# A change to a kernel

A Trainium2 kernel in raw Bass. Each change is traced through the code before it is run; then its result is given, and at the end why.

## The inputs

From the reference program:

~~~python
kernel_name = 'mk_prb_d1_jaxref_r8_3470d4'
~~~

The reference program's inputs, by name, type and shape:

~~~text
L0_attn_inputs: float32 [4, 1024, 128]
L0_attn_Wq: float32 [128, 128]
L0_attn_bq: float32 [128]
L0_attn_Wk: float32 [128, 128]
L0_attn_bk: float32 [128]
L0_attn_Wv: float32 [128, 128]
L0_attn_bv: float32 [128]
L0_attn_Wo: float32 [128, 128]
L0_attn_bo: float32 [128]
L0_ffn_w_gate: float32 [352, 128]
L0_ffn_w_up: float32 [352, 128]
L0_ffn_w_down: float32 [128, 352]
~~~

## The kernel

This version passes the check below. Parts that the changes do not touch are left out, as marked.

~~~python
from contextlib import ExitStack
import concourse.bass as bass
from concourse import mybir
F32 = mybir.dt.float32
BF16 = mybir.dt.bfloat16
I32 = mybir.dt.int32
ALU = mybir.AluOpType
ACT = mybir.ActivationFunctionType
AX = mybir.AxisListType
P = 128
B, S, E = 4, 1024, 128
H = 16
D = E // H
I = 352
NT = B * S // P
GT = 4
NG = B * S // (GT * P)
GW = GT * P
QUADS = H // 4
KT = S // P
HALF = S // 2
UNITS = 2 * KT
NU = B * QUADS * UNITS
BLK = 16
IC = [(0, 128), (128, 128), (256, I - 256)]
LN_EPS = 1e-5
LN_TILES = [slice(0, KT), slice(KT, NT)]
SCALE = float(D) ** -0.5
SLOPES = [2.0 ** (-8.0 * (h + 1) / H) for h in range(H)]
ROUND = 1.5 * 2.0 ** 22
EXP_BITS = 0x7F800000
TWO_ONES = 1 + (0x3F80 / 2 ** 23)
Q_PART = [0, 0, 0, 1, 1, 2]
K_PART = [0, 1, 2, 0, 1, 0]
C = len(Q_PART)
HROWS = D * C
ROW_BIAS = HROWS
ROW_MAX = ROW_BIAS + 3
ROW_END = ROW_MAX + 2
XROWS = P // 2
assert len(K_PART) == C and ROW_END <= XROWS
W_GATE, W_UP, W_DOWN = 0, 3 * P, 6 * P
W_END = 6 * P + I
PW = 2 * P
JOB_0 = W_END + 2 * PW
PI = 2 * I
NP = NT // 2
QKV_IN = 16 * 6
W_IN = 16 * 7
X_LOADS = 4
PARTS_IN = 16 * 6
GATHERED = 16 * 4
BIAS_IN = 16 * 2
MAX_IN = 16 * 2
LEAD = 22
CHUNKS = 2 * B * QUADS * UNITS
HALVES = 2 * B * QUADS
FFN_FIRST, FFN_LAST = 6, 229
AT_END = ("turn", "pvT")
IN_DVE_RING = ("pvT", "bvo")
def turn_unit(m):
    return (16 * m + 15 - LEAD) // 2 + 1
def chunk(pos):
    m, c = divmod(pos, 16)
    n, half = divmod(m, 2)
    x, g, qt = c % 2, c // 8, c // 2 % 4
    return m, n // QUADS, n % QUADS, half, x, g, qt
def unit_of(U):
    n, u = divmod(U, UNITS)
    return n // QUADS, n % QUADS, u // KT, u % KT
HEAD = tuple((x, g) for x in ((LEAD + 1) % 2, LEAD % 2) for g in range(2))
LAST = (CHUNKS - LEAD) // 2
RINGED = LAST + 1
TAIL_BANKS = 5
def head(U, j):
    return HEAD[j] if U < LAST else HEAD[2 * (j % 2) + j // 2]
FROM_XT = {("gate", 0): 1, ("gate", 1): 3, ("up", 0): 10, ("up", 1): 11, ("hT", 0): 21, ("hT", 1): 27,
           ("down", 0): 28, ("down", 1): 29}
ROUNDED = 13
def norm_unit(b):
    return 1 if b == 1 else 60 * b - 59
def parts_unit(g):
    return 60 * (g // 2 - 1) + 16 + 15 * (g % 2)
def plan():
    at, busy = {}, set()
    def put(first, *job):
        place = job[0] in AT_END
        while (first, place) in busy:
            first += 1
        busy.add((first, place))
        at[job] = first
        return first
    for U, job in enumerate(("bvo", "gT", "uT", "dT")):
        put(U, job)
    for m in range(HALVES):
        if m >= LEAD // 16:
            put(turn_unit(m), "turn", m)
        put(KT * (m + 1) + (2 if m + 1 < HALVES else 1), "pvT", m)
    for p in range(NP):
        start = FFN_FIRST + (FFN_LAST - FFN_FIRST) * p // (NP - 1)
        U = put(start, "xT", p)
        for kind in ("gate", "up", "hT", "down"):
            if kind == "hT":
                U += ROUNDED - 1
            for t in range(2):
                U = put(max(U + 1, start + FROM_XT[kind, t]), kind, p, t)
    for b in range(1, B):
        for g in (2 * b, 2 * b + 1):
            U = norm_unit(b) + 1 + 4 * (g % 2)
            for name in ("xnT", "q", "k"):
                U = put(U + 1, name, g)
            assert U < parts_unit(g)
            put(max(U, QUADS * UNITS * (b - 1) + 2) + 1, "v", g)
    U = 0
    for hb in range(2 * B):
        U = put(max(U, at["pvT", hb // 2 * 8 + 6 + hb % 2], at["down", 2 * hb + 1, 1] - 1) + 1, "ctxT", hb)
        for i in range(2):
            U = put(max(U, at["down", 2 * hb + 1, 1]) + 1 + i, "wo", hb, i)
    return at
AT = plan()
JOBS = {}
for _job, _unit in AT.items():
    JOBS.setdefault(_unit, []).append(_job)
def middle(U):
    return [job for job in JOBS.get(U, ()) if job[0] not in AT_END]
def end(U):
    return [job for job in JOBS.get(U, ()) if job[0] in AT_END]
def rings():
    act, dve = {}, {}
    def to_act(*key):
        act[key] = len(act)
    def to_dve(*key):
        dve[key] = len(dve)
    for g in range(2):
        for name in ("xnT", "q", "k", "v"):
            to_act(name, g)
    for pos in range(LEAD):
        to_dve("max", pos)
        if pos == 17:
            to_act("turn", 0)
    def to_ring(job):
        (to_dve if job[0] in IN_DVE_RING else to_act)(*job)
    for U in range(NU + 2 * KT):
        for i in range(2):
            if LEAD + 2 * U + i < CHUNKS:
                to_dve("max", LEAD + 2 * U + i)
            for j in (2 * i, 2 * i + 1):
                if U < NU:
                    to_act("exp", U, j)
            for job in middle(U) if i == 0 else ():
                to_ring(job)
        for job in end(U):
            to_ring(job)
    return act, dve
ST, MX = rings()
def attn_ffn(nc, x, wq, bq, wk, bk, wv, bv, wo, bo, wg, wu, wd, out):
    with ExitStack() as ctx:
        def sb(name, shape, dt):
            return ctx.enter_context(nc.sbuf_tensor(name, shape, dt))
        def psum(name, shape, dt):
            return ctx.enter_context(nc.psum_tensor(name, shape, dt))
        def sem(name):
            return ctx.enter_context(nc.semaphore(name))
# ... lines 164 to 191 left out
        q_rows = nc.dram_tensor("q_rows", [P, C, B * S], BF16, kind="Internal").ap()
        k_rows = nc.dram_tensor("k_rows", [P, C, B * S], BF16, kind="Internal").ap()
        bias_rows = nc.dram_tensor("bias_rows", [H, 3, S], BF16, kind="Internal").ap()
        m_rows = [nc.dram_tensor(f"m_rows{i}", [2, 2, 2, 4, P], BF16, kind="Internal").ap() for i in range(2)]
# ... lines 196 to 210 left out
        hid = sb("hid", [P, PI], F32)
        down_s = sb("down_s", [P, PW], F32)
        hq = sb("hq", [P, 2, 3 * P], F32)
        hqT = [sb(f"hqT{i}", [P, 3 * P], F32) for i in range(2)]
        zb = sb("zb", [P, JOB_0], F32)
        mb = sb("mb", [P, JOB_0], F32)
        am, scn, inv, sc = (sb(n, [P, JOB_0 // BLK], F32) for n in ("am", "scn", "inv", "sc"))
        dist, bias_f = probs[1][0:H, 0:2, :], probs[1][0:H, 2:4, :]
        dist, bias_f = (a.rearrange("h t s -> h (t s)") for a in (dist, bias_f))
        bias_p = probs[2][0:H, 0:3, :].rearrange("h t s -> h (t s)").bitcast(BF16).rearrange("h (c s) -> h c s", c=3)
        qkv_in = sem("qkv_in")
        w_in = sem("w_in")
        x_in = [sem(f"x_in{i}") for i in range(X_LOADS)]
        ident_ok = sem("ident_ok")
        ident_b_ok = sem("ident_b_ok")
        dist_ok = sem("dist_ok")
        pad_ok = sem("pad_ok")
        ones_ok = sem("ones_ok")
        v_zero_ok = sem("v_zero_ok")
        pool_step = sem("pool_step")
        dve_step = sem("dve_step")
        bias_ok = sem("bias_ok")
        bias_out = sem("bias_out")
        bias_in = [sem(f"bias_in{i}") for i in range(QUADS)]
        var_ok = sem("var_ok")
        std_ok = sem("std_ok")
        bqs_ok = sem("bqs_ok")
        ln_ok = sem("ln_ok")
        xn_ok = sem("xn_ok")
        two_parts_ok = sem("two_parts_ok")
        parts_ok = sem("parts_ok")
        parts_out = [sem(f"parts_out{i}") for i in range(2)]
        gathered = [sem(f"gathered{i}") for i in range(QUADS)]
        parts_max_ok = sem("parts_max_ok")
        m_out = [sem(f"m_out{i}") for i in range(2)]
        m_in = [sem(f"m_in{i}") for i in range(2)]
        st_full = sem("st_full")
        st_free = sem("st_free")
        mx_full = sem("mx_full")
        mx_free = sem("mx_free")
        pv_done = sem("pv_done")
        pv_kept = sem("pv_kept")
        bv_ok = sem("bv_ok")
        bo_ok = sem("bo_ok")
        xb_ok = sem("xb_ok")
        max_abs_ok = sem("max_abs_ok")
        inv_ok = sem("inv_ok")
        hid_ok = sem("hid_ok")
        down_ok = sem("down_ok")
        out_ok = sem("out_ok")
        z_ok = sem("z_ok")
        pow_ok = sem("pow_ok")
        quant_ok = sem("quant_ok")
        stored = [sem(f"stored{i}") for i in range(2)]
        x_tok = x.rearrange("b (t p) e -> (b t) p e", p=P)
        out_tok = out.rearrange("b (t p) e -> (b t) p e", p=P)
        block = ctx.enter_context(nc.Block())
        def blocks(ap):
            return ap.rearrange("p (n k) -> p n k", k=BLK)
        def spread(ap):
            return ap.unsqueeze(2).to_broadcast([ap.shape[0], ap.shape[1], BLK])
        tail = ST["exp", RINGED, 0]
        pvT_slot = MX["pvT", HALVES - 2] % 2
        def bank(*key):
            n = ST[key]
            if n >= tail and (n - tail) % TAIL_BANKS < 2:
                return mx[1 - pvT_slot][:, 512 * ((n - tail) % TAIL_BANKS):][:, 0:512]
            i = (n if n < tail else tail + (n - tail) % TAIL_BANKS - 2) % 3
            return low[:, 512 * i:512 * i + 512]
        def slot(*key):
            return mx[pvT_slot if key == ("pvT", HALVES - 1) else MX[key] % 2]
        def pair_x(p):
            return xn_s[p // 4 % 2][:, p % 4 * PW:(p % 4 + 1) * PW]
        def head_rows(x, end):
            return slice(XROWS * x, XROWS * x + end)
        def job_cols(job):
            return JOB_0 if job == 0 else PI + (PW if job + 1 < NP else 0)
        def x_cols(job):
            first = W_END if job == 0 else PI
            return [(first + i * PW, p) for i, p in enumerate((0, 1) if job == 0 else (job + 1,)) if p < NP]
        @block.sync
        def _(sp):
            for i in range(2):
                sp.sem_inc(stored[i], 16)
            q_flat = q_rows.rearrange("r c s -> (r c) s")
            k_flat = k_rows.rearrange("r c s -> (r c) s")
            def x_load(g):
                sp.dma_start(x_s[:, g * GW:(g + 1) * GW].rearrange("p (t e) -> p t e", e=E),
                             x_tok[g * GT:(g + 1) * GT].rearrange("t p e -> p t e")).then_inc(
                                 x_in[g * X_LOADS // NG], 16)
            for g in range(2):
                x_load(g)
            for dst, src in ((wq_s, wq), (wk_s, wk), (wv_s, wv)):
                sp.dma_start(dst[:], src).then_inc(qkv_in, 16)
            for dst, src in ((bq_s, bq), (bk_s, bk), (bv_s, bv)):
                sp.dma_start(dst[:], src.rearrange("(p a) -> p a", a=1)).then_inc(qkv_in, 16)
            for g in range(2, NG):
                x_load(g)
            for base, w in ((W_GATE, wg), (W_UP, wu)):
                sp.dma_start(w_all[:, base:base + 2 * P].rearrange("p (c k) -> p c k", k=P),
                             w[0:2 * P, :].rearrange("(c p) k -> p c k", p=P)).then_inc(w_in, 16)
                sp.dma_start(w_all[0:IC[2][1], base + 2 * P:base + 3 * P], w[2 * P:I, :]).then_inc(w_in, 16)
            sp.dma_start(w_all[:, W_DOWN:W_DOWN + I], wd).then_inc(w_in, 16)
            sp.dma_start(wo_s[:], wo).then_inc(w_in, 16)
            sp.dma_start(bo_s[:], bo.rearrange("(a e) -> a e", a=1).to_broadcast([P, E])).then_inc(w_in, 16)
            def part_rows(part):
                return slice(*((0, 3), (3, 5), (5, 6))[part])
            def q_part(g, part):
                to = q_rows[:, part_rows(part), g * GW:(g + 1) * GW]
                sp.dma_start(to, qk_p[g % 2][0][:, part:part + 1, :].to_broadcast([P, to.shape[1], GW])).then_inc(
                    parts_out[g % 2], 16)
            def k_parts(g, part):
                to = k_rows[:, part_rows(part), g * GW:(g + 1) * GW]
                sp.dma_start(to, qk_p[g % 2][1][:, 0:to.shape[1], :]).then_inc(parts_out[g % 2], 16)
            def parts_to_dram(g):
                sp.wait_ge(two_parts_ok, g + 1)
                q_part(g, 0)
                q_part(g, 1)
                k_parts(g, 1)
                k_parts(g, 2)
                sp.wait_ge(parts_ok, g + 1)
                q_part(g, 2)
                k_parts(g, 0)
            def gather(b, quad):
                r0, col = 32 * quad * C, b * S
                if b:
                    sp.wait_ge(st_free, ST["exp", ((b - 1) * QUADS + quad + 1) * UNITS - 1, 3] + 1)
                for i in range(2):
                    sp.wait_ge(parts_out[i], (b + 1) * PARTS_IN)
                for to, rows in ((q_op, q_flat), (k_op, k_flat)):
                    for x in range(2):
                        sp.dma_start(to[quad][XROWS * x:XROWS * x + HROWS, :, :],
                                     rows[r0:r0 + 4 * HROWS, col:col + S].rearrange(
                                         "(g x r) s -> x r g s", g=2, x=2)[x]).then_inc(gathered[quad], 16)
            def bias_rows_in(quad):
                for x in range(2):
                    sp.dma_start(k_op[quad][XROWS * x + ROW_BIAS:XROWS * x + ROW_MAX, :, :],
                                 bias_rows[4 * quad:4 * quad + 4].rearrange("(g x) c s -> x c g s", x=2)[x]).then_inc(
                                     bias_in[quad], 16)
            def max_rows(m):
                i, quad, half = m % 2, m // 2 % QUADS, m % 2
                sp.wait_ge(st_free, ST["turn", m] + 1)
                if m >= 2:
                    sp.wait_ge(m_in[i], m // 2 * MAX_IN)
                sp.dma_start(m_rows[i].rearrange("c x g t q -> (c x g t) q"), max_t[i][:]).then_inc(m_out[i], 16)
                sp.wait_ge(m_out[i], (m // 2 + 1) * 16)
                for part in range(2):
                    sp.dma_start(q_op[quad][ROW_MAX + part:P:XROWS, :, half * HALF:(half + 1) * HALF],
                                 m_rows[i][part].rearrange("x g t q -> x g (t q)")).then_inc(m_in[i], 16)
            def store(g, t0, t1):
                i = g % 2
                sp.wait_ge(out_ok, 2 * g + t1 * 2 // GT)
                sp.dma_start(out_tok[g * GT + t0:g * GT + t1].rearrange("t p e -> p t e"),
                             o_s[i][:, t0 * P:t1 * P].rearrange("p (t e) -> p t e", e=E)).then_inc(stored[i], 16)
            sp.wait_ge(bias_ok, 1)
            sp.dma_start(bias_rows, bias_p).then_inc(bias_out, 16)
            sp.wait_ge(ones_ok, 1)
            sp.wait_ge(bias_out, 16)
            for quad in range(QUADS):
                bias_rows_in(quad)
            for g in range(2):
                parts_to_dram(g)
            for quad in range(QUADS):
                gather(0, quad)
            max_rows(0)
            for U in range(NU + 2 * KT):
                for job in JOBS.get(U - 1, ()):
                    if job[0] == "turn":
                        max_rows(job[1])
                for g in range(2, NG):
                    if parts_unit(g) + 6 == U:
                        parts_to_dram(g)
                for b in range(1, B):
                    for quad in range(QUADS):
                        if max(parts_unit(2 * b + 1) + 7, (b - 1) * QUADS * UNITS + (quad + 1) * UNITS + 1) == U:
                            gather(b, quad)
                for job in JOBS.get(U - 3, ()):
                    if job[0] == "wo" and job[2] == 1:
                        if job[1] + 1 < NG:
                            store(job[1], 0, GT)
            for t in (0, GT // 2):
                store(NG - 1, t, t + GT // 2)
            for i in range(2):
                sp.wait_ge(stored[i], 16 + 16 * NG // 2 + 16 * i)
        @block.gpsimd
        def _(pool):
            steps = [0]
            def mark(ins):
                steps[0] += 1
                ins.then_inc(pool_step, 1)
            def settle():
                pool.wait_ge(pool_step, steps[0])
            def link(ins):
                mark(ins)
                settle()
            link(nc.gpsimd.memset(ident[:], 0.0))
            nc.gpsimd.affine_select(out=ident[:], in_=ident[:], compare_op=ALU.not_equal, fill=1.0, base=0,
                                    pattern=[[-1, P]], channel_multiplier=1).then_inc(ident_ok, 1)
            link(nc.gpsimd.memset(slope[:], 0.0))
            for h in range(H):
                link(nc.gpsimd.affine_select(out=slope[:], in_=slope[:], compare_op=ALU.not_equal, fill=SLOPES[h],
                                             base=-h, pattern=[[0, 1]], channel_multiplier=1))
# ... lines 413 to 421 left out
            def last_parts(g):
                i = g % 2
                pool.wait_ge(two_parts_ok, g + 1)
                nc.gpsimd.tensor_tensor(qk_p[i][0][:, 2, :], qk_r[i][0], qk_p[i][0][:, 1, :], ALU.subtract)
                nc.gpsimd.tensor_tensor(qk_p[i][1][:, 2, :], qk_r[i][1], qk_p[i][1][:, 1, :],
                                        ALU.subtract).then_inc(parts_ok, 1)
# ... lines 428 to 431 left out
            pool.wait_ge(ident_ok, 1)
            nc.gpsimd.tensor_scalar(bv_w[:], ident[:], 0.0, bv_s[:, 0:1], ALU.mult, ALU.add).then_inc(bv_ok, 1)
            def scale_to_grid(job):
                pool.wait_ge(inv_ok, job + 1)
                w, values = (W_END, w_all) if job == 0 else (PI, hid)
                mark(nc.gpsimd.tensor_tensor(blocks(zb[:, 0:w]), blocks(values[:]), spread(inv[:, 0:w // BLK]), ALU.mult))
                for c, p in x_cols(job):
                    mark(nc.gpsimd.tensor_tensor(blocks(zb[:, c:c + PW]), blocks(pair_x(p)),
                                                 spread(inv[:, c // BLK:(c + PW) // BLK]), ALU.mult))
                settle()
                pool.sem_inc(z_ok, 1)
            def add_power(job):
                w = job_cols(job)
                z, m = zb[:, 0:w], mb[:, 0:w]
                pool.wait_ge(pow_ok, job + 1)
                link(nc.gpsimd.tensor_scalar(m, m, 1.0, ROUND, ALU.max, ALU.mult))
                link(nc.gpsimd.tensor_tensor(z, z, m, ALU.add))
            def take_power(job):
                w = job_cols(job)
                z, m = zb[:, 0:w], mb[:, 0:w]
                link(nc.gpsimd.tensor_tensor(z, z, m, ALU.subtract))
            def scale_back(job):
                if job == 0:
                    mark(nc.gpsimd.tensor_tensor(blocks(w_all[:]), blocks(zb[:, 0:W_END]), spread(sc[:, 0:W_END // BLK]),
                                                 ALU.mult))
                else:
                    n = PI // BLK
                    if job >= 2:
                        pool.wait_ge(st_full, ST["hT", job - 2, 1] + 1)
                    mark(nc.gpsimd.tensor_tensor(
                        hq[:, :, 0:I].rearrange("p t (n k) -> p t n k", k=BLK),
# ... lines 463 to 472 left out
            def add_bias(b):
                pool.wait_ge(bo_ok, 1)
                for i in range(2):
                    group = x_s[:, b * S + i * GW:b * S + (i + 1) * GW].rearrange("p (t e) -> p t e", e=E)
                    ins = nc.gpsimd.tensor_tensor(group, group, bo_s[:].unsqueeze(1).to_broadcast([P, GT, E]), ALU.add)
                ins.then_inc(xb_ok, 1)
            def normalize(g):
                b, i = g // 2, g % 2
                pool.wait_ge(ln_ok, 2)
                for t in range(GT):
                    c = (i * GT + t) * P
                    ins = nc.gpsimd.tensor_scalar(xn_s[b % 2][:, c:c + P], x_s[:, b * S + c:b * S + c + P],
                                                  rstd[:, g * GT + t:g * GT + t + 1], nmr[:, g * GT + t:g * GT + t + 1],
                                                  ALU.mult, ALU.add)
                ins.then_inc(xn_ok, 1)
            def three_parts(g, j, name):
# ... lines 489 to 500 left out
            def swish(p):
                pool.wait_ge(st_free, ST["gate", p, 1] + 1)
                link(nc.gpsimd.tensor_scalar(tanh_s[:], tanh_s[:], 1.0, None, ALU.add))
                link(nc.gpsimd.tensor_tensor(gate_s[:], tanh_s[:], gate_s[:], ALU.mult))
            def hidden(p, t):
                half = slice(t * I, (t + 1) * I)
                pool.wait_ge(st_free, ST["up", p, t] + 1)
                link(nc.gpsimd.tensor_tensor(hid[:, half], gate_s[:, half], up_s[:, half], ALU.mult))
                pool.sem_inc(hid_ok, 1)
            def add_down(p, t):
                to = x_s[:, p * PW + t * P:p * PW + (t + 1) * P]
                pool.wait_ge(st_free, ST["down", p, t] + 1)
                pool.wait_ge(xb_ok, p // 4 + 1)
                link(nc.gpsimd.tensor_tensor(to, to, down_s[:, t * P:(t + 1) * P], ALU.add))
                pool.sem_inc(down_ok, 1)
            def add_wo(hb, i):
                to = o_s[hb % 2][:, i * PW:(i + 1) * PW]
                pool.wait_ge(st_free, ST["wo", hb, i] + 1)
                nc.gpsimd.tensor_tensor(to, to, x_s[:, hb * GW + i * PW:hb * GW + (i + 1) * PW], ALU.add).then_inc(out_ok, 1)
            def max_parts(m):
                pool.wait_ge(mx_free, MX["max", 16 * m + 15] + 1)
                if m >= 2:
                    pool.wait_ge(st_full, ST["turn", m - 2] + 1)
                link(nc.gpsimd.tensor_copy(neg_parts[m % 2][:, 0:16], neg_max[m % 2][:]))
                link(nc.gpsimd.tensor_tensor(neg_parts[m % 2][:, 16:32], neg_max[m % 2][:], neg_parts[m % 2][:, 0:16],
                                             ALU.subtract))
                pool.sem_inc(parts_max_ok, 1)
# ... lines 528 to 533 left out
            for U in range(NU + 2 * KT):
# ... lines 535 to 540 left out
                for job in JOBS.get(U - 1, ()):
                    if job[0] == "gate" and job[2] == 1:
                        swish(job[1])
                    elif job[0] == "up":
                        hidden(job[1], job[2])
                    elif job[0] == "down":
                        add_down(job[1], job[2])
                    elif job[0] == "wo" and job[1] + 1 < NG:
                        add_wo(job[1], job[2])
                for p in range(NP):
                    up = AT["up", p, 1]
                    if U == up + 5:
                        scale_to_grid(p + 1)
                    if U == up + 7:
                        add_power(p + 1)
                    if U == up + 9:
                        take_power(p + 1)
                    if U == up + 10:
                        scale_back(p + 1)
                for g in range(2, NG):
                    if U == norm_unit(g // 2):
                        normalize(g)
# ... lines 563 to 567 left out
        def _(act):
            def std(part):
                act.wait_ge(var_ok, part + 1)
                ln_part = ln[:, :, LN_TILES[part]]
                nc.scalar.activation(ln_part[:, 1, :], ln_part[:, 0, :], ACT.Sqrt).then_inc(std_ok, 1)
            def full(*key):
                act.wait_ge(st_full, ST[key] + 1)
            def normalize(g):
                for t in range(GT):
                    ins = nc.scalar.activation(xn_s[0][:, (g * GT + t) * P:(g * GT + t + 1) * P],
                                               x_s[:, (g * GT + t) * P:(g * GT + t + 1) * P], ACT.Identity,
                                               scale=rstd[:, g * GT + t:g * GT + t + 1],
                                               bias=nmr[:, g * GT + t:g * GT + t + 1])
                ins.then_inc(xn_ok, 1)
            def keep_xnT(g):
                full("xnT", g)
                if g >= 2:
                    act.wait_ge(st_full, ST["v", g - 2] + 1)
                nc.scalar.copy(xnT_s[g % 2][:], bank("xnT", g)).then_inc(st_free, 1)
            def keep_q(g):
                full("q", g)
                if g >= 2:
                    act.wait_ge(parts_ok, g - 1)
                if g < 2:
                    nc.scalar.activation(qk_p[g][0][:, 0, :], bank("q", g), ACT.Identity, bias=bqs_s[:, 0:1], scale=SCALE)
                nc.scalar.activation(qk_f[g % 2][0][:], bank("q", g), ACT.Identity, bias=bqs_s[:, 0:1],
                                     scale=SCALE).then_inc(st_free, 1)
            def keep_k(g):
                full("k", g)
                if g < 2:
                    nc.scalar.activation(qk_p[g][1][:, 0, :], bank("k", g), ACT.Identity, bias=bk_s[:, 0:1])
                nc.scalar.activation(qk_f[g % 2][1][:], bank("k", g), ACT.Identity, bias=bk_s[:, 0:1]).then_inc(st_free, 1)
            def keep_v(g):
                b, i = g // 2, g % 2
                full("v", g)
                act.wait_ge(v_zero_ok, min(b, 1) + 1)
                if b >= 2:
                    act.wait_ge(pv_done, (b - 1) * QUADS * UNITS)
                nc.scalar.copy(v_op[b % 2][:, i * GT:(i + 1) * GT, :, 0:D].rearrange("p t h d -> p (t h) d"),
                               bank("v", g).rearrange("p (c d) -> p c d", d=D)).then_inc(st_free, 1)
            def exponential(U, j):
                if U < NU:
                    x, g = head(U, j)
                    full("exp", U, j)
                    nc.scalar.activation(probs[U % 3][:, 2 * g + x, :], bank("exp", U, j), ACT.Exp).then_inc(st_free, 1)
            def keep_turn(m):
                full("turn", m)
                if m >= 2:
                    act.wait_ge(m_out[m % 2], m // 2 * 16)
                nc.scalar.copy(max_t[m % 2][:], bank("turn", m)[0:32, 0:64].bitcast(BF16)).then_inc(st_free, 1)
            def job_on_scalar(job):
                kind, p = job[0], job[1] if len(job) > 1 else 0
                if kind == "xT":
                    full("xT", p)
                    if p:
                        act.wait_ge(st_full, ST["up", p - 1, 1] + 1)
                    nc.scalar.copy(xqT[:], bank("xT", p)[:, 0:PW]).then_inc(st_free, 1)
                elif kind == "gate":
                    t = job[2]
                    full("gate", p, t)
                    if p:
                        act.wait_ge(hid_ok, 2 * p)
                    nc.scalar.activation(tanh_s[:, t * I:(t + 1) * I], bank("gate", p, t)[:, 0:I], ACT.Tanh, scale=0.5)
                    nc.scalar.mul(gate_s[:, t * I:(t + 1) * I], bank("gate", p, t)[:, 0:I], 0.5).then_inc(st_free, 1)
                elif kind == "up":
                    t = job[2]
                    full("up", p, t)
                    if p:
                        act.wait_ge(hid_ok, 2 * p)
                    nc.scalar.copy(up_s[:, t * I:(t + 1) * I], bank("up", p, t)[:, 0:I]).then_inc(st_free, 1)
                elif kind == "down":
                    t = job[2]
                    full("down", p, t)
                    if p:
                        act.wait_ge(down_ok, 2 * p - 1 + t)
                    nc.scalar.copy(down_s[:, t * P:(t + 1) * P], bank("down", p, t)[:, 0:P]).then_inc(st_free, 1)
                elif kind == "wo" and p + 1 < NG:
                    i = job[2]
                    full("wo", p, i)
                    act.wait_ge(stored[p % 2], (p // 2 + 1) * 16)
                    nc.scalar.copy(o_s[p % 2][:, i * PW:(i + 1) * PW], bank("wo", p, i)[:, 0:PW]).then_inc(st_free, 1)
                elif kind == "hT":
                    t = job[2]
                    full("hT", p, t)
                    if p:
                        act.wait_ge(st_full, ST["down", p - 1, t] + 1)
                    nc.scalar.copy(hqT[t][:], bank("hT", p, t)[:, 0:3 * P]).then_inc(st_free, 1)
                elif kind == "xnT":
                    keep_xnT(p)
# ... lines 657 to 669 left out
                elif kind in ("gT", "uT"):
                    full(kind)
                    nc.scalar.copy((gT_s if kind == "gT" else uT_s)[:], bank(kind)[:, 0:I]).then_inc(st_free, 1)
                elif kind == "dT":
                    full("dT")
# ... lines 675 to 694 left out
            for U in range(NU + 2 * KT):
                if 3 <= U < NU:
                    act.wait_ge(pv_done, U - 2)
                for j in range(4):
                    exponential(U, j)
                    if j == 0 and U % KT == 1 and KT < U <= NU + 1:
# ... lines 701 to 704 left out
                        nc.scalar.copy(pv_s[:], pv).then_inc(pv_kept, 1)
                    for job in middle(U) if j == 1 else ():
                        job_on_scalar(job)
                for job in end(U):
                    job_on_scalar(job)
        @block.vector
        def _(dve):
            count = [0]
            def mark(ins):
                count[0] += 1
                ins.then_inc(dve_step, 1)
            def settle():
                dve.wait_ge(dve_step, count[0])
            def link(ins):
                mark(ins)
                settle()
            def full(*key):
                dve.wait_ge(mx_full, MX[key] + 1)
            def norm_stats(part):
                tiles = LN_TILES[part]
                for load in range(tiles.start * X_LOADS // NT, tiles.stop * X_LOADS // NT):
                    dve.wait_ge(x_in[load], 16 * NG // X_LOADS)
                    for t in range(load * NT // X_LOADS, (load + 1) * NT // X_LOADS):
                        mark(nc.vector.bn_stats(stats[:, t, :], x_s[:, t * P:(t + 1) * P]))
                settle()
                for t in range(tiles.start, tiles.stop):
                    mark(nc.vector.bn_aggr(mv[:, t, :], stats[:, t, :]))
                settle()
                nc.vector.tensor_scalar(ln[:, 0, tiles], mv[:, tiles, 1], LN_EPS, None, ALU.add).then_inc(var_ok, 1)
            def norm_scale(part):
                tiles = LN_TILES[part]
                var, std, r, w0, w1 = (ln[:, k, tiles] for k in range(5))
                dve.wait_ge(var_ok, part + 1)
                dve.wait_ge(std_ok, part + 1)
                link(nc.vector.reciprocal(r, std))
                link(nc.vector.tensor_tensor(w0, r, r, ALU.mult))
                link(nc.vector.tensor_tensor(w1, w0, var, ALU.mult))
                link(nc.vector.tensor_scalar(w0, w1, -0.5, 1.5, ALU.mult, ALU.add))
                link(nc.vector.tensor_tensor(rstd[:, tiles], w0, r, ALU.mult))
                link(nc.vector.tensor_tensor(w1, mv[:, tiles, 0], rstd[:, tiles], ALU.mult))
                nc.vector.tensor_scalar(nmr[:, tiles], w1, -1.0, None, ALU.mult).then_inc(ln_ok, 1)
            def alibi():
                dve.wait_ge(dist_ok, 1)
                link(nc.vector.tensor_scalar(bias_f, dist, slope[:, 0:1], None, ALU.mult))
                link(nc.vector.tensor_copy(bias_p[:, 0, :], bias_f))
                link(nc.vector.tensor_tensor(dist, bias_f, bias_p[:, 0, :], ALU.subtract))
                link(nc.vector.tensor_copy(bias_p[:, 1, :], dist))
                nc.vector.tensor_tensor(bias_p[:, 2, :], dist, bias_p[:, 1, :], ALU.subtract).then_inc(bias_ok, 1)
            def two_parts(g):
                for j, name in ((0, "q"), (1, "k")):
                    dve.wait_ge(st_free, ST[name, g] + 1)
                    link(nc.vector.tensor_tensor(qk_r[g][j], qk_f[g][j][:], qk_p[g][j][:, 0, :], ALU.subtract))
                    ins = nc.vector.tensor_copy(qk_p[g][j][:, 1, :], qk_r[g][j])
                ins.then_inc(two_parts_ok, 1)
            def weight_maxima():
                dve.wait_ge(w_in, W_IN)
                dve.wait_ge(pad_ok, 2)
                n = W_END // BLK
                mark(nc.vector.tensor_reduce(am[:, 0:n], blocks(w_all[:]), AX.X, ALU.max, apply_absolute_value=True))
            def x_maxima(job):
                for c, p in x_cols(job):
                    dve.wait_ge(xn_ok, p // 2 + 1)
                    mark(nc.vector.tensor_reduce(am[:, c // BLK:(c + PW) // BLK], blocks(pair_x(p)), AX.X, ALU.max,
                                                 apply_absolute_value=True))
            def hidden_maxima(job, t):
                n = I // BLK
                dve.wait_ge(hid_ok, 2 * (job - 1) + t + 1)
                mark(nc.vector.tensor_reduce(am[:, t * n:(t + 1) * n], blocks(hid[:, t * I:(t + 1) * I]), AX.X, ALU.max,
                                             apply_absolute_value=True))
            def block_scales(job):
                n = job_cols(job) // BLK
                settle()
                if job:
                    dve.wait_ge(quant_ok, job)
                mark(nc.vector.tensor_scalar(sc[:, 0:n], am[:, 0:n], 1.0 / 6.0, 1e-12, ALU.mult, ALU.max))
                mark(nc.vector.tensor_scalar(scn[:, 0:n], am[:, 0:n], (1.0 + 2.0 ** -22) / 6.0, 1e-12,
                                             ALU.mult, ALU.max))
            def block_inverses(job):
                n = job_cols(job) // BLK
                settle()
                nc.vector.reciprocal(inv[:, 0:n], scn[:, 0:n]).then_inc(inv_ok, 1)
            def powers(job):
                w = job_cols(job)
                dve.wait_ge(z_ok, job + 1)
                nc.vector.tensor_scalar(mb[:, 0:w].bitcast(I32), zb[:, 0:w].bitcast(I32), EXP_BITS, None,
                                        ALU.bitwise_and).then_inc(pow_ok, 1)
            def reduce_chunk(pos):
                m, b, quad, half, x, g, qt = chunk(pos)
                to = neg_max[m % 2][:, 8 * x + 4 * g + qt:8 * x + 4 * g + qt + 1]
                full("max", pos)
                if pos % 16 == 0 and m >= 2:
                    dve.wait_ge(parts_max_ok, m - 1)
                nc.vector.tensor_reduce(to, slot("max", pos)[:], AX.X, ALU.max, negate=True).then_inc(mx_free, 1)
                if pos == 15:
                    dve.wait_ge(mx_free, MX["max", pos] + 1)
                    link(nc.vector.tensor_copy(neg_parts[m % 2][:, 0:16], neg_max[m % 2][:]))
                    nc.vector.tensor_tensor(neg_parts[m % 2][:, 16:32], neg_max[m % 2][:], neg_parts[m % 2][:, 0:16],
                                            ALU.subtract).then_inc(parts_max_ok, 1)
            def job_on_vector(job):
                kind, p = job[0], job[1] if len(job) > 1 else 0
                if kind == "pvT":
                    b, quad, half = p // 8, p // 2 % QUADS, p % 2
                    full("pvT", p)
                    heads = slot("pvT", p)[:, 0:512].rearrange("p (t h c) -> p t h c", h=4, c=32)
                    if b >= 2 and quad == 0 and half == 0:
                        dve.wait_ge(st_full, ST["ctxT", 2 * b - 3] + 1)
                    link(nc.vector.reciprocal(pv_r[:].rearrange("p (t h) -> p t h", h=4), heads[:, :, :, D]))
                    nc.vector.tensor_tensor(
                        ctx_s[b % 2][:, 4 * half:4 * half + 4, 32 * quad:32 * quad + 32].rearrange(
                            "p t (h d) -> p t h d", d=D), heads[:, :, :, 0:D],
                        pv_r[:].rearrange("p (t h) -> p t h", h=4).unsqueeze(3).to_broadcast([P, 4, 4, D]),
                        ALU.mult).then_inc(mx_free, 1)
                elif kind == "bvo":
                    full("bvo")
                    link(nc.vector.tensor_tensor(bo_s[:], slot("bvo")[:, 0:P], bo_s[:], ALU.add))
                    dve.sem_inc(mx_free, 1)
                    dve.sem_inc(bo_ok, 1)
            mark(nc.vector.memset(v_op[0][:], 0.0))
            norm_stats(0)
            norm_scale(0)
            settle()
            nc.vector.memset(v_op[0][:, :, :, D:D + 1], 1.0).then_inc(v_zero_ok, 1)
            alibi()
            dve.wait_ge(ident_ok, 1)
            nc.vector.tensor_copy(ident_b[:], ident[:]).then_inc(ident_b_ok, 1)
            for g in range(2):
                two_parts(g)
            norm_stats(1)
            norm_scale(1)
            weight_maxima()
            x_maxima(0)
            block_scales(0)
            block_inverses(0)
            for pos in range(LEAD):
                if pos == 8:
                    powers(0)
                reduce_chunk(pos)
            def add_last_wo(hb, i):
                to = o_s[hb % 2][:, i * PW:(i + 1) * PW]
                dve.wait_ge(st_full, ST["wo", hb, i] + 1)
                dve.wait_ge(down_ok, 2 * NP)
                dve.wait_ge(stored[hb % 2], (hb // 2 + 1) * 16)
                nc.vector.tensor_tensor(to, bank("wo", hb, i)[:, 0:PW], x_s[:, hb * GW + i * PW:hb * GW + (i + 1) * PW],
                                        ALU.add).then_inc(out_ok, 1)
            for U in range(NU + 2 * KT):
                for i in range(2):
                    pos = LEAD + 2 * U + i
                    for job in middle(U) if i == 1 else ():
                        if job[0] in IN_DVE_RING:
                            job_on_vector(job)
                        elif job[0:2] == ("wo", NG - 1):
                            add_last_wo(job[1], job[2])
                    if pos < CHUNKS:
                        reduce_chunk(pos)
                    for p in range(NP):
                        up0, up1 = AT["up", p, 0], AT["up", p, 1]
                        if (U, i) == (up0 + 1, 1):
                            x_maxima(p + 1)
                        if (U, i) == (up0 + 2, 1):
                            hidden_maxima(p + 1, 0)
                        if (U, i) == (up1 + 2, 1):
                            hidden_maxima(p + 1, 1)
                        if (U, i) == (up1 + 3, 1):
                            block_scales(p + 1)
                        if (U, i) == (up1 + 4, 1):
                            block_inverses(p + 1)
                        if (U, i) == (up1 + 6, 1):
                            powers(p + 1)
                for job in end(U):
                    job_on_vector(job)
        @block.tensor
        def _(pe):
            def free_bank(*key):
                if ST[key] >= tail:
                    if ST[key] < tail + 2:
                        pe.wait_ge(mx_free, MX["max", CHUNKS - 1] + 1)
                    pe.wait_ge(st_free, ST[key] - TAIL_BANKS + 1)
                elif ST[key] >= 3:
                    pe.wait_ge(st_free, ST[key] - 2)
            def free_slot(*key):
                if key == ("pvT", HALVES - 1):
                    pe.wait_ge(mx_free, MX["pvT", HALVES - 2] + 1)
                elif MX[key] >= 2:
                    pe.wait_ge(mx_free, MX[key] - 1)
            def project(name, g):
                i = g % 2
                free_bank(name, g)
                if name == "xnT":
                    pe.wait_ge(xn_ok, g + 1)
                    for t in range(GT):
                        c = (i * GT + t) * P
                        ins = nc.tensor.transpose(bank("xnT", g)[:, t * P:(t + 1) * P], xn_s[g // 2 % 2][:, c:c + P], ident[:])
                    ins.then_inc(st_full, 1)
                    return
                pe.wait_ge(st_free, ST["xnT", g] + 1)
                if name == "v":
                    for t in range(GT):
                        ins = nc.tensor.matmul(bank("v", g)[:, t * P:(t + 1) * P], xnT_s[i][:, t * P:(t + 1) * P], wv_s[:],
                                               start=True, stop=True)
                    ins.then_inc(st_full, 1)
                else:
                    nc.tensor.matmul(bank(name, g), (wq_s if name == "q" else wk_s)[:], xnT_s[i][:],
                                     start=True, stop=True).then_inc(st_full, 1)
            def half_chunk(pos, kh):
# ... lines 909 to 915 left out
                if kh == 0:
                    free_slot("max", pos)
                ins = nc.tensor.matmul(slot("max", pos)[:, 512 * kh:512 * kh + 512], q, k, start=True, stop=True)
                if kh == 1:
                    ins.then_inc(mx_full, 1)
            def turn(m):
                free_bank("turn", m)
                pe.wait_ge(ident_b_ok, 1)
                pe.wait_ge(parts_max_ok, m + 1)
                nc.tensor.transpose(bank("turn", m)[0:32, 0:64].bitcast(BF16), neg_parts[m % 2][:],
                                    ident_b[:]).then_inc(st_full, 1)
            def score(U, j):
                b, quad, half, kt = unit_of(U)
                x, g = head(U, j)
                r = head_rows(x, ROW_END)
                if j == 0 and kt == 0:
                    m = U // KT
                    pe.wait_ge(m_in[m % 2], (m // 2 + 1) * MAX_IN)
                free_bank("exp", U, j)
                nc.tensor.matmul(bank("exp", U, j), k_op[quad][r, g, kt * P:(kt + 1) * P],
                                 q_op[quad][r, g, half * HALF:(half + 1) * HALF], start=True, stop=True).then_inc(st_full, 1)
            def value_product(U):
                b, quad, half, kt = unit_of(U)
                if kt == 0 and U:
                    pe.wait_ge(pv_kept, U // KT)
                if U % (QUADS * UNITS) == 0:
                    pe.wait_ge(st_free, ST["v", 2 * b + 1] + 1)
                pe.wait_ge(st_free, ST["exp", U, 3] + 1)
                for hh in range(4):
                    ins = nc.tensor.matmul(pv[32 * hh:32 * hh + 32, :], v_op[b % 2][:, kt, 4 * quad + hh, :],
                                           probs[U % 3][:, hh, :], start=(kt == 0), stop=(kt == KT - 1),
                                           tile_position=(0, 32 * hh))
                ins.then_inc(pv_done, 1)
            def job_on_array(job):
                kind, p = job[0], job[1] if len(job) > 1 else 0
                if kind == "xT":
                    free_bank("xT", p)
                    pe.wait_ge(quant_ok, max(p, 1))
                    for t in range(2):
                        ins = nc.tensor.transpose(bank("xT", p)[:, t * P:(t + 1) * P], xq[p % 2][:, t * P:(t + 1) * P], ident[:])
                    ins.then_inc(st_full, 1)
                elif kind == "gate":
                    t = job[2]
                    free_bank("gate", p, t)
                    pe.wait_ge(st_free, max(ST["xT", p], ST["gT",]) + 1)
                    nc.tensor.matmul(bank("gate", p, t)[:, 0:I], xqT[:, t * P:(t + 1) * P], gT_s[:],
                                     start=True, stop=True).then_inc(st_full, 1)
                elif kind == "up":
                    t = job[2]
                    free_bank("up", p, t)
                    pe.wait_ge(st_free, max(ST["xT", p], ST["uT",]) + 1)
                    nc.tensor.matmul(bank("up", p, t)[:, 0:I], xqT[:, t * P:(t + 1) * P], uT_s[:],
                                     start=True, stop=True).then_inc(st_full, 1)
                elif kind == "hT":
                    t = job[2]
                    free_bank("hT", p, t)
                    pe.wait_ge(quant_ok, p + 2)
                    for c in range(3):
                        ins = nc.tensor.transpose(bank("hT", p, t)[:, c * P:(c + 1) * P], hq[:, t, c * P:(c + 1) * P],
                                                  ident[:])
                    ins.then_inc(st_full, 1)
                elif kind == "down":
                    t = job[2]
                    free_bank("down", p, t)
                    pe.wait_ge(st_free, max(ST["hT", p, t], ST["dT",]) + 1)
                    for c, (_, n) in enumerate(IC):
                        ins = nc.tensor.matmul(bank("down", p, t)[:, 0:P], hqT[t][0:n, c * P:(c + 1) * P],
                                               dT_s[0:n, c * P:(c + 1) * P], start=(c == 0), stop=(c == 2))
                    ins.then_inc(st_full, 1)
# ... lines 985 to 1015 left out
                elif kind in ("gT", "uT"):
                    free_bank(kind)
                    pe.wait_ge(quant_ok, 1)
                    base = W_GATE if kind == "gT" else W_UP
                    for c, (i0, n) in enumerate(IC):
                        ins = nc.tensor.transpose(bank(kind)[:, i0:i0 + n], w_all[0:n, base + c * P:base + (c + 1) * P],
# ... lines 1022 to 1043 left out
            for U in range(NU + 2 * KT):
                for i in range(2):
# ... lines 1046 to 1051 left out
                    if 0 < U <= NU and i == 1:
                        value_product(U - 1)
                    for job in middle(U) if i == 0 else ():
                        job_on_array(job)
                for job in end(U):
                    job_on_array(job)
_INS = ["L0_attn_inputs", "L0_attn_Wq", "L0_attn_bq", "L0_attn_Wk", "L0_attn_bk", "L0_attn_Wv", "L0_attn_bv",
        "L0_attn_Wo", "L0_attn_bo", "L0_ffn_w_gate", "L0_ffn_w_up", "L0_ffn_w_down"]
_OUTS = [((B, S, E), "float32")]
def kernel(**inputs):
# ... lines 1062 to 1067 left out
    for name in _INS:
        a = _np.ascontiguousarray(inputs[name])
        arrays[f"in_{name}_dram"] = a
        args.append(nc.dram_tensor(f"in_{name}_dram", a.shape, _mybir.dt.from_np(a.dtype), kind="ExternalInput").ap())
    for i, (shape, dtype) in enumerate(_OUTS):
        dt = _mybir.dt.from_np(_np.dtype(dtype))
        args.append(nc.dram_tensor(f"out_{i}_dram", shape, dt, kind="ExternalOutput").ap())
# ... lines 1075 to 1078 left out
~~~

## The check

Each version is built for the chip and then run in the instruction-level simulator with its race detector on. The run must end, and the outputs must be finite and agree with the reference within bounds. A version can fail by a data race, a semaphore race, a deadlock, NaN or inf, wrong values, a read of memory that it has not written, or a refusal by the build. The simulator fills memory that was never written with NaN and refuses most reads of bytes that still belong to an earlier tile.

## Change 1, to the kernel above

~~~diff
--- before.py
+++ after.py
@@ -55,7 +55,7 @@
 LEAD = 22
 CHUNKS = 2 * B * QUADS * UNITS
 HALVES = 2 * B * QUADS
-FFN_FIRST, FFN_LAST = 6, 229
+FFN_FIRST, FFN_STEP = 6, 15
 AT_END = ("turn", "pvT")
 IN_DVE_RING = ("pvT", "bvo")
 def turn_unit(m):
@@ -74,8 +74,8 @@
 TAIL_BANKS = 5
 def head(U, j):
     return HEAD[j] if U < LAST else HEAD[2 * (j % 2) + j // 2]
-FROM_XT = {("gate", 0): 1, ("gate", 1): 3, ("up", 0): 10, ("up", 1): 11, ("hT", 0): 21, ("hT", 1): 27,
-           ("down", 0): 28, ("down", 1): 29}
+FROM_XT = {("gate", 0): 2, ("gate", 1): 4, ("up", 0): 7, ("up", 1): 9, ("hT", 0): 23, ("hT", 1): 26,
+           ("down", 0): 28, ("down", 1): 31}
 ROUNDED = 13
 def norm_unit(b):
     return 1 if b == 1 else 60 * b - 59
@@ -97,13 +97,13 @@
             put(turn_unit(m), "turn", m)
         put(KT * (m + 1) + (2 if m + 1 < HALVES else 1), "pvT", m)
     for p in range(NP):
-        start = FFN_FIRST + (FFN_LAST - FFN_FIRST) * p // (NP - 1)
+        start = FFN_FIRST + FFN_STEP * p
         U = put(start, "xT", p)
-        for kind in ("gate", "up", "hT", "down"):
-            if kind == "hT":
-                U += ROUNDED - 1
-            for t in range(2):
-                U = put(max(U + 1, start + FROM_XT[kind, t]), kind, p, t)
+        for kind, t in FROM_XT:
+            U = U + (ROUNDED if (kind, t) == ("hT", 0) else 1)
+            if p + 1 < NP or kind in ("gate", "up"):
+                U = max(U, start + FROM_XT[kind, t])
+            U = put(U, kind, p, t)
     for b in range(1, B):
         for g in (2 * b, 2 * b + 1):
             U = norm_unit(b) + 1 + 4 * (g % 2)
@@ -258,6 +258,7 @@
         hid_ok = sem("hid_ok")
         down_ok = sem("down_ok")
         out_ok = sem("out_ok")
+        last_out_ok = sem("last_out_ok")
         z_ok = sem("z_ok")
         pow_ok = sem("pow_ok")
         quant_ok = sem("quant_ok")
@@ -359,7 +360,10 @@
                                  m_rows[i][part].rearrange("x g t q -> x g (t q)")).then_inc(m_in[i], 16)
             def store(g, t0, t1):
                 i = g % 2
-                sp.wait_ge(out_ok, 2 * g + t1 * 2 // GT)
+                if g + 1 < NG:
+                    sp.wait_ge(out_ok, 2 * g + t1 * 2 // GT)
+                else:
+                    sp.wait_ge(last_out_ok, t1 * 2 // GT)
                 sp.dma_start(out_tok[g * GT + t0:g * GT + t1].rearrange("t p e -> p t e"),
                              o_s[i][:, t0 * P:t1 * P].rearrange("p (t e) -> p t e", e=E)).then_inc(stored[i], 16)
             sp.wait_ge(bias_ok, 1)
@@ -845,7 +849,7 @@
                 dve.wait_ge(down_ok, 2 * NP)
                 dve.wait_ge(stored[hb % 2], (hb // 2 + 1) * 16)
                 nc.vector.tensor_tensor(to, bank("wo", hb, i)[:, 0:PW], x_s[:, hb * GW + i * PW:hb * GW + (i + 1) * PW],
-                                        ALU.add).then_inc(out_ok, 1)
+                                        ALU.add).then_inc(last_out_ok, 1)
             for U in range(NU + 2 * KT):
                 for i in range(2):
                     pos = LEAD + 2 * U + i
~~~

### Trace

1. The diff, hunk by hunk.
 - Constants: `FFN_LAST` goes, `FFN_STEP = 15` comes.
 - `FROM_XT`: new unit offsets for gate, up, hT, down. This moves `AT`, `JOBS` and the `ST` ring, hence the `low`/`mx` banks.
 - `plan()`: start is `6 + 15*p`. One loop runs over the dict keys. For p = 15, hT and down ignore their offsets.
 - New semaphore `last_out_ok`.
 - `store`: group 7 waits on `last_out_ok`, the others on `out_ok`.
 - `add_last_wo`: increments `last_out_ok`.

2. FFN placement. The dict yields gate0, gate1, up0, up1, hT0, hT1, down0, down1. For p=0: xT 6, gate 8, 10, up 13, 15, hT 29, 32, down 34, 37 (hT: 15+13=28, raised to 29). For p=7: xT 111, gate 113, 115, up 118, 120, hT 134, 137, down 139, 142. The residues mod 15 are 6, 8, 10, 13, 0, 14, 2, 4, 7, all distinct, so no FFN job displaces another. For p=14: xT 216, up 223, 225, hT 239, 242, down 244, 247. For p=15: xT 231, gate 233, 235, up 238, 240, hT 253, 254, down 255, 256. All lie below 272, the loop end.

3. Projections and `assert U < parts_unit(g)`. Units 0 to 3 hold bvo, gT, uT, dT.
 - g=2: xnT 4, q 5, k 7 (<16), v 9. g=3: xnT 11, q 12, k 14 (<31), v 16.
 - g=4: xnT 63, q 65, k 69 (<76), v 71. g=5: xnT 72, q 76, k 78 (<91), v 80.
 - g=6: xnT 123, q 125, k 129 (<136), v 131. g=7: xnT 132, q 136, k 138 (<151), v 140.
 The assertion holds. Does `keep_v` hang? g=4 waits `pv_done >= 64`, which value_product(63) gives at unit 64, before 71. g=6 needs 128, given at unit 128, before 131. Closed.

4. Does the rounding chain still meet hT? Relative to start_p: x_maxima +8, hidden(p,0) on Pool +8, hidden_maxima(0) +9, hidden(p,1) +10, hidden_maxima(1) +11, block_scales +12, inverses +13, scale_to_grid +14, powers +15, add_power +16, take_power +18, scale_back +19. PE takes hT at +23. For p=15 scale_back(16) is at 250 and hT at 253, behind `pe.wait_ge(quant_ok, p + 2)`. Every producer is in an earlier unit than its waiter.

5. Single buffers across pairs.
 - `hid`: hidden(p+1,0) at +23 is after scale_to_grid(p+1) at +14 on Pool, whose reads end in `settle()`. The DVE maxima finished before `inv_ok`.
 - `gate_s`, `tanh_s`, `up_s`: ACT waits `hid_ok >= 2*p`, given at +10 of the previous pair, and gate(p+1,0) is at +17. swish(p) is at +5, before hidden at +8.
 - `hq`: scale_back(job) waits `ST["hT", job - 2, 1]`. That is hT(p-1,1) at +11, before +19. In PE order it is also after xT(p) at +0, so `xq` of pair p has been read too. The rest of scale_back is partly left out.
 - `xqT`: ACT waits for up(p-1,1) at -6.
 - `hqT[t]`: ACT waits for down(p-1,t), at +13 and +16, before hT at +23 and +26.
 - `down_s`: `down_ok >= 2*p - 1 + t` equals add_down(p-1,t), because the down jobs stay in p order.
 - `am`, `sc`, `scn`, `inv`: block_scales waits `quant_ok >= job`; x_maxima of the next pair is at +23, after block_scales at +12 on DVE and its inverses' settle at +13.

6. Does x_maxima or normalize meet the wrong batch in `xn_s`? Pair 4 is read at p=2 (unit 44), with normalization at unit 1. Pair 8 is read at p=6 (104), after 61. Pair 12 is read at p=10 (164), after 121. In the other direction, pair 3 is last read by scale_to_grid(2) at unit 35, before normalize at 61; pair 7 by job 6 at 95, before 121. Both ends are on Pool, the DVE reader closed by `inv_ok`.

7. ctxT and wo.
 - hb=0: pvT(6) is at 58, ctxT 61. wo(0,0) slides through the crowded units to 84, wo(0,1) is 86. ctxT(1) is 87, wo(1) 91 and 93.
 - ctxT(2) is 144, wo(2) 146 and 151, ctxT(3) 153.
 - Could the slide strand DVE? pvT(16) at 138 waits for ctxT(1), done at 87. pvT(24) at 202 waits for ctxT(3) at 153. Not stranded.
 - `stored[0] >= 32` for wo(2,0) needs store(0), issued at 89, before 146.
 - add_wo(hb) reads `x_s` one unit after wo, and every wo is after down(2hb+1,1), so on Pool the read follows the linked add_down.

8. The end. ctxT(6) follows pvT(30) at 250, so 251; wo(6,0) 252. wo(6,1) asks for 254 and finds 254, 255 and 256 taken, so 257. pvT(31) is at the end of 257, ctxT(7) 258, wo(7,0) 259, wo(7,1) 261. add_down(15,1) runs on Pool at 257, and `dve.wait_ge(down_ok, 2 * NP)` needs exactly 32. store(6) comes at 260, inside the loop.

9. Does the missing `st_free` of wo(7,*) block someone? They are the last two ST entries. wo(7,1) waits for `ST - TAIL_BANKS + 1`, which counts only up to the entry five earlier. Nothing later waits.

10. Tail banks. `MX` holds only max, bvo and pvT, so `pvT_slot` does not move. Entries tail and tail+1 use `mx[1 - pvT_slot]` after waiting for max 511, reduced at unit 244. pvT(30) and pvT(31) use the other slot. Entry tail+2 reuses low bank tail%3, whose earlier holder tail-3 is covered by `st_free >= tail - 2`. Any later entry waits for the holder five back. The new job mix changes counts only, and the ring rule is independent of them. Different banks do not collide, as the Trainium skill's PSUM page states.

11. Ring order against engine order. At most one middle job falls in a unit. `rings()` puts it after exp 1, and ACT runs it at j == 1. The bodies of job_on_array and job_on_scalar are partly left out; the printed branches keep this order.

12. Semaphore values. `out_ok` now gets 2 per group from Pool for g = 0..6. store(g) waits `2*g + 2`, at most 14, and the increments have one producer. `last_out_ok` gets 1 and 2 from DVE; store(7,0,2) waits 1, store(7,2,4) waits 2. Could DVE's first increment cover the wrong half? i=0 writes columns 0 to 255, tiles 0 and 1, the half stored first. `stored[1] >= 64` for group 7 is 16 plus groups 1, 3, 5. The final waits of 80 and 96 match 16+4*16 and 16+3*16+2*16.

13. `add_down` waits on `xb_ok`, incremented by Pool itself in add_bias, whose call sites are left out. The first down per batch is at 34, 94, 154, 214, with add_down a unit later. Under the old offsets, 6+28 gave 34 and the starts for p = 4, 8, 12 were 65, 124, 184, at least 28 before their downs; the new units are the same or later, so Pool order is not worsened.

14. Weighing. No cycle, uncovered buffer or miscounted wait was found. The riskiest new access is the group 7 output path: DVE writes `o_s[1]` and SP stores it, closed by `sp.wait_ge(last_out_ok, t1 * 2 // GT)`; next comes hT(15,0) at 253, closed by `quant_ok >= 17`. The forecast is that the version passes.

Verdict before the run: it passes the check (chance of passing: 91 in 100).

### Result

The version passed the check. It also gave the right result on a Trainium2 chip.

## Why change 1 passed

A near version failed with a semaphore race:

~~~text
SemaphoreRace: DVE (I-6341) increments semaphore 151:out_ok from 14 to 15 and is not ordered after SP (I-462)'s wait for it >= 14, which can be met by Pool (I-1645) (incremented it to 14) and also by this update: on hardware the wait may pass after either.
~~~

From that version to this one:

~~~diff
--- before.py
+++ after.py
@@ -259,4 +259,5 @@
         down_ok = sem("down_ok")
         out_ok = sem("out_ok")
+        last_out_ok = sem("last_out_ok")
         z_ok = sem("z_ok")
         pow_ok = sem("pow_ok")
@@ -360,5 +361,8 @@
             def store(g, t0, t1):
                 i = g % 2
-                sp.wait_ge(out_ok, 2 * g + t1 * 2 // GT)
+                if g + 1 < NG:
+                    sp.wait_ge(out_ok, 2 * g + t1 * 2 // GT)
+                else:
+                    sp.wait_ge(last_out_ok, t1 * 2 // GT)
                 sp.dma_start(out_tok[g * GT + t0:g * GT + t1].rearrange("t p e -> p t e"),
                              o_s[i][:, t0 * P:t1 * P].rearrange("p (t e) -> p t e", e=E)).then_inc(stored[i], 16)
@@ -846,5 +850,5 @@
                 dve.wait_ge(stored[hb % 2], (hb // 2 + 1) * 16)
                 nc.vector.tensor_tensor(to, bank("wo", hb, i)[:, 0:PW], x_s[:, hb * GW + i * PW:hb * GW + (i + 1) * PW],
-                                        ALU.add).then_inc(out_ok, 1)
+                                        ALU.add).then_inc(last_out_ok, 1)
             for U in range(NU + 2 * KT):
                 for i in range(2):
~~~

`out_ok` now has one producer, Pool. `store(6)` waits `out_ok >= 14`, which only `add_wo(6, 1)` can complete; DVE's final increments go to `last_out_ok`, read only by group 7's stores.

In the near version DVE also incremented `out_ok`. By the plan, down(15,1) is at 256 and wo(6,1) slides to 257, so Pool runs `add_down(15, 1)` at 257 and `add_wo(6, 1)` at 258. DVE's `dve.wait_ge(down_ok, 2 * NP)` therefore no longer implies Pool's 14th increment. Its `stored[1] >= 64` concerns store(5), and nothing orders it after SP's wait for 14. That is the message: Pool or DVE may meet it. SP could then store group 6 before its second half is added (not run on a chip).

The kernel before the change shared the semaphore safely: wo(6,1) was at 254 and down(15,1) at 258, so Pool's increment at 255 preceded the `down_ok` value that releases DVE. The new plan reversed this order.

The deciding rule comes from the message: a wait must not be meetable by a rival increment that nothing orders. The orders come from the code.

The trace in hindsight. The forecast was right. Step 12 decided it: "the increments have one producer". Step 8 has `add_down(15, 1)` at 257 and wo(6,1) at 257, hence Pool's add at 258, but the inversion was not drawn from it; step 14 names group 7's store as the riskiest place, while the near failure was group 6's wait. Step 13 rested on left-out `add_bias` call sites, and steps 5 and 11 partly on left-out bodies of `scale_back`, `job_on_array` and `job_on_scalar`.

To carry over. When a rescheduling moves jobs on one engine and two engines increment one semaphore, recompute whether the second engine's release still implies the first engine's last increment that the wait counts, or the wait itself, or check that each wait has a single producer.
